# A change to a kernel

A Trainium2 kernel in raw Bass. Each change is traced through the code before it is run; then its result is given, and at the end why.

## The inputs

The reference program's inputs, by name, type and shape:

~~~text
x: float32 [4096, 128]
adj: float32 [4096, 4096]
L0_gnn_kernel: float32 [128, 128]
L0_gnn_bias: float32 [128]
L0_gnn_beta: float32 [4096]
L0_ffn_gamma: float32 [128]
L0_ffn_beta: float32 [128]
L0_ffn_Wr: float32 [128, 8]
L0_ffn_br: float32 [8]
L0_ffn_W1: float32 [8, 128, 256]
L0_ffn_b1: float32 [8, 256]
L0_ffn_W2: float32 [8, 256, 128]
L0_ffn_b2: float32 [8, 128]
L1_gnn_W: float32 [128, 128]
L1_gnn_B: float32 [128]
L1_ffn_Wg: float32 [128, 8]
L1_ffn_bg: float32 [8]
L1_ffn_bias: float32 [8]
L1_ffn_W1: float32 [8, 128, 256]
L1_ffn_b1: float32 [8, 256]
L1_ffn_W2: float32 [8, 256, 128]
L1_ffn_b2: float32 [8, 128]
~~~

## The kernel

This version passes the check below. Parts that the changes do not touch are left out, as marked.

~~~python
import concourse.bass as bass
from concourse import mybir
from contextlib import ExitStack
def gnn_moe_two_layers(nc, x_t, adj_t, kern0, bias0, beta_t, gamma, beta_ln, wr, br, w1a, b1a, w2a, b2a,
                       wm, bm, wg, bg, gate_bias, w1b, b1b, w2b, b2b, out):
    F32, F32R, U32 = mybir.dt.float32, mybir.dt.float32r, mybir.dt.uint32
    ALU, ACT = mybir.AluOpType, mybir.ActivationFunctionType
    P = 128
    N = adj_t.shape[0]
    D = kern0.shape[0]
    E = wr.shape[1]
    H = w1a.shape[1] // E
    HC = H // P
    T = N // P
    BK = 512
    NB = N // BK
    K4 = BK // P
    EPS = 1e-5
    G = 6
    NG = 5
    S1 = 3
    S2 = 5
    NF = 3
    Q = N // 4
    assert D == P and T == G * NG + 2 and NB == 8 and HC == 2 and E == 8
    CUTOFF = 1.0
    TINY = 1e-18
    ctx = ExitStack()
    with ctx:
        def sb(name, shape, dt=F32):
# ... lines 31 to 37 stand in the diff
        def at(name, offset, shape, dt=F32):
            return nc.alloc_sbuf_tensor_at(name, shape, dt, offset=offset)
        R_C = ARENA + TB
        R_R = R_C + NG * TB
        R_A = R_R + S2 * TB
        X = at("X", ARENA, [P, N])
        o = R_A + TB // 8 * 5
        seed = at("seed", o, [2 * E, E * P])
        o += E * P * 4
# ... lines 47 to 61 stand in the diff
        o = R_R + 3 * TB
        NP = 4
        hid = [at(f"hid{s}", o + s * HC * BB, [P, HC, BK]) for s in range(NP)]
        hlo = [at(f"hlo{s}", o + s * HC * BB, [P, HC, BK], F32R) for s in range(NP)]
        hhi = [at(f"hhi{s}", R_A + s * HC * BB, [P, HC, BK], F32R) for s in range(2)]
        XTh = [at(f"XTh{s}", R_A + (4 + s) * BB, [P, BK], F32R) for s in range(2)]
        XTl = [at(f"XTl{s}", R_A + (6 + s) * BB, [P, BK], F32R) for s in range(2)]
        o = R_R + 4 * TB
        XL = at("XL", o, [P, BK])
        XLe = at("XLe", o + BB, [P, BK])
        YS = at("YS", o + 2 * BB, [P, BK])
        AGS = at("AGS", o + 3 * BB, [P, BK])
        xT = at("xT", o + 4 * BB, [P, BK])
        xTe = at("xTe", o + 5 * BB, [P, BK])
        wT = [at(f"wT{s}", o + (6 + s) * BB, [2 * E, BK], F32R) for s in range(2)]
        WBY = E * H * 4
        W1h, W1l, W1raw, W2h, W2l, W2raw = [], [], [], [], [], []
        for L, o in ((0, R_R + TB), (1, R_C)):
            for name, hi, lo, raw, k in (("W1", W1h, W1l, W1raw, 0), ("W2", W2h, W2l, W2raw, 2)):
                hi.append(at(f"{name}h{L}", o + k * WBY, [P, E * H], F32R))
                lo.append(at(f"{name}l{L}", o + (k + 1) * WBY, [P, E * H], F32R))
                raw.append(at(f"{name}raw{L}", o + (k + 1) * WBY, [P, E * H]))
        sel = sb("sel", [2 * E, E * P], F32R)
        ident = sb("ident", [P, P])
        Kw = sb("Kw", [P, D])
        Wm = sb("Wm", [P, D])
        Bm = sb("Bm", [P, D])
        B0 = sb("B0", [P, D])
        Wrt = [sb("Wr", [P, E]), sb("Wg", [P, E])]
# ... lines 91 to 94 left out
        b1t = [sb("b1_0", [P, E * HC]), sb("b1_1", [P, E * HC])]
        b2r = [sb("b2r0", [2 * E, D]), sb("b2r1", [2 * E, D])]
        b2h = [sb("b2h0", [2 * E, D], F32R), sb("b2h1", [2 * E, D], F32R)]
        b2l = [sb("b2l0", [2 * E, D], F32R), sb("b2l1", [2 * E, D], F32R)]
        btile = sb("btile", [P, T])
        scl = sb("scl", [P, T])
# ... lines 101 to 107 left out
        xs = [sb(f"xs{s}", [P, D]) for s in range(2)]
# ... lines 109 to 113 left out
        mv = sb("mv", [P, T, 2])
        ve = sb("ve", [P, T])
        rs = sb("rs", [P, T])
        lg = sb("lg", [P, K4, E])
        mx = sb("mx", [P, K4, 8])
        ix = sb("ix", [P, K4, 8], U32)
        ixf = sb("ixf", [P, 2, K4])
        dm = sb("dm", [P, K4])
        ex = sb("ex", [P, K4])
        sm = sb("sm", [P, K4])
        wp = sb("wp", [P, 2, K4])
        oh = sb("oh", [P, 2, K4, E])
        wf = sb("wf", [P, K4, E])
# ... lines 127 to 139 stand in the diff
        loaded2 = [sem(f"loaded2_{s}") for s in range(S2)]
        consts = sem("consts")
        kw_ready = sem("kw_ready")
        smalls = sem("smalls")
        stats_done = sem("stats_done")
        aggr_done = sem("aggr_done")
        var_ready = sem("var_ready")
        rstd_ready = sem("rstd_ready")
        normed = sem("normed")
# ... lines 149 to 153 left out
        split1 = sem("split1")
        split2 = sem("split2")
# ... lines 156 to 160 left out
        lo1_ready = sem("lo1_ready")
        prod_a = sem("prod_a")
        prod1 = sem("prod1")
        loaded_c = sem("loaded_c")
        c_saved = sem("c_saved")
        c_restored = sem("c_restored")
        c_masked = sem("c_masked")
        c_log = sem("c_log")
        c_inverse = sem("c_inverse")
# ... lines 170 to 179 stand in the diff
        mp_ready = sem("mp_ready")
        mp_free = sem("mp_free")
        me_ready = sem("me_ready")
        me_free = sem("me_free")
        xh_ready = sem("xh_ready")
        xt_ready = sem("xt_ready")
        route = sem("route")
        gap_ready = sem("gap_ready")
# ... lines 188 to 191 left out
        hid_ready = sem("hid_ready")
# ... lines 193 to 203 left out
        prod2 = sem("prod2")
# ... lines 205 to 207 left out
        def blk(b):
            return bass.ds(b * BK, BK)
# ... lines 210 to 220 left out
        def blocks(eng, body):
# ... lines 222 to 226 left out
        def ahead_of(b, e, par, steps):
            if e + steps < E:
                return b, e + steps, par
            return None if last(b) else (b + 1, e + steps - E, 1 - par)
        def first(b):
            return isinstance(b, int) and b == 0
        def last(b):
            return isinstance(b, int) and b == NB - 1
# ... lines 235 to 241 stand in the diff
        for L, b2 in ((0, b2a), (1, b2b)):
            params += [(b2r[L][0:E, :], b2), (b2r[L][E:2 * E, :], b2)]
        PARAMS = len(params)
        block = ctx.enter_context(nc.Block())
        @block.sync
        def _(sp):
            def load_x(c):
                sp.dma_start(X[:, c * 8 * P:(c + 1) * 8 * P], x_t[:, c * 8 * P:(c + 1) * 8 * P]).then_inc(x_in[c], 16)
            def load1(t, s):
                sp.wait_ge(prod1, t + 1)
                sp.dma_start(ring1[s][:, :], adj_t[tile(t), :]).then_inc(loaded1[s], 16)
# ... lines 253 to 256 left out
            def group_loads1(g):
                sp.dma_start(C[:, bass.ds(g * N, N)], adj_t[tile(g * G + 1), :]).then_inc(loaded_c, 16)
                for k in range(1, G):
                    load1(g * G + (1 + k), (1 + k) % S1)
                    if first(g) and k == 2:
                        sp.dma_start(W1raw[0][:, :], w1a).then_inc(w_in[0], 16)
                        sp.dma_start(W2raw[0][:, :], w2a).then_inc(w_in[0], 16)
            group_loads1(0)
            with sp.Fori(1, NG) as g:
# ... lines 266 to 280 stand in the diff
            sp.wait_ge(me_free, NB * M_END[0])
            load2(6, 4)
            with sp.Fori(1, NG) as g:
                for k in range(1, G):
                    sp.wait_ge(prod2, g * G + (k - G + 3))
                    load2(g * G + (1 + k), k - 1)
            sp.dma_start(W1raw[1][:, :], w1b).then_inc(w_in[1], 16)
            sp.dma_start(W2raw[1][:, :], w2b).then_inc(w_in[1], 16)
            for s, t in ((0, 0), (1, T - 1)):
                sp.wait_ge(prod2, (NG - 1) * G + (s + 1) + 3)
                load2(t, s)
            def store(b):
                sp.wait_ge(me_free, me_no(1, b, 0) + 1)
                sp.dma_start(out[:, blk(b)], X[:, blk(b)]).then_inc(stored, 16)
            with sp.Fori(0, NB - 1) as b:
                store(b)
            store(NB - 1)
            sp.wait_ge(stored, 16 * NB)
        @block.gpsimd
        def _(pool):
            pool.memset(ident[:, :], 0.0).then_inc(consts, 1)
            pool.memset(seed[:, :], 0.0).then_inc(consts, 1)
            for s in range(2):
                pool.memset(xs[s][:, D - 1:D], 1.0).then_inc(consts, 1)
# ... lines 305 to 311 left out
            pool.affine_select(out=ident[:, :], in_=ident[:, :], compare_op=ALU.not_equal, fill=1.0, base=0,
                               pattern=[[-1, P]], channel_multiplier=1).then_inc(consts, 1)
            v = seed[:, :].rearrange("p (e q) -> p e q", q=P)
            for r in range(2):
                if r:
                    pool.wait_ge(consts, 11)
                pool.affine_select(out=v, in_=v, compare_op=ALU.not_equal, fill=1.0, base=-E * r,
                                   pattern=[[-1, E], [0, P]], channel_multiplier=1).then_inc(consts, 1)
            def first_powers(c):
# ... lines 321 to 329 stand in the diff
                pool.wait_ge(xs_f, t + 1)
                pool.wait_ge(prod1, t + 2)
                pool.tensor_tensor(X[:, tile(t)], X[:, tile(t)], B0[:, :], ALU.add).then_inc(biased, 1)
                pool.tensor_copy(xsh[s][:, :], xs[s][:, :]).then_inc(xs_h, 1)
# ... lines 334 to 354 stand in the diff
            def stage(L, b):
                pool.tensor_copy(AGS[:, :], AG[:, blk(b)]).then_inc(staged, 1)
            def end(b):
                pool.wait_ge(e_var, b + 1)
                pool.tensor_tensor(rse[:, :], vee[:, :], nhalf[:, 0:K4], ALU.pow).then_inc(e_rstd, 1)
            def gate_exp(L, b):
                pool.wait_ge(gap_ready, b + (NB * L + 1))
                pool.tensor_tensor(ex[:, :], euler[:, :], dm[:, :], ALU.pow).then_inc(exp_ready, 1)
            def low_hidden(L, b, e):
                n = expert_no(L, b, e)
                pool.wait_ge(hi_ready, n + 1)
                for c in range(HC):
                    pool.tensor_tensor(hlo[e % NP][:, c, :], hid[e % NP][:, c, :], hhi[e % 2][:, c, :].bitcast(F32),
                                       ALU.subtract).then_inc(lo_ready, 1)
            def experts(L):
                pool.wait_ge(evac_a[L], 1)
# ... lines 371 to 373 left out
                pool.wait_ge(evac_a[L], 4)
                pool.wait_ge(evac_v[L], 4)
# ... lines 376 to 379 left out
                def body(b, par):
                    for e in range(E):
# ... lines 382 to 388 left out
                        if e == 4 and L == 0 and not first(b):
# ... lines 390 to 401 left out
                    end(NB - 1)
            experts(0)
            def message(k, t, s):
                pool.wait_ge(prod2, k + 1)
                pool.tensor_copy(xs[s][:, :], MSG[:, tile(t)]).then_inc(msg_staged, 1)
            pool.wait_ge(me_free, NB * M_END[0])
            with pool.Fori(0, NG) as g:
                for k in range(G):
# ... lines 410 to 416 stand in the diff
            def settle():
                nc.vector.memset(scratch[:, :], 0.0)
            def norm_stats(n, src, factor, eps):
                settle()
                for k in range(K4):
                    ins = nc.vector.bn_stats(st[:, k, :], src(k))
                ins.then_inc(stats_done, 1)
                dve.wait_ge(stats_done, n + (N_FIRST + 1))
# ... lines 425 to 430 left out
            def normalise(n, src):
                dve.wait_ge(rstd_ready, n + (N_FIRST + 1))
                for k in range(K4):
                    ins = nc.vector.tensor_scalar(XL[:, k * P:(k + 1) * P], src(k), mv[:, k, 0:1], rs[:, k:k + 1],
# ... lines 435 to 446 left out
                dve.wait_ge(e_aggr, b + 1)
                nc.vector.tensor_scalar(vee[:, :], mve[:, :, 1], EPS, None, ALU.add).then_inc(e_var, 1)
            def end_normalise(b):
                dve.wait_ge(e_rstd, b + 1)
                for k in range(K4):
                    ins = nc.vector.tensor_scalar(XLe[:, k * P:(k + 1) * P], X[:, tile(b * K4 + k)], mve[:, k, 0:1],
                                                  rse[:, k:k + 1], ALU.subtract, ALU.mult)
                ins.then_inc(e_normed, 1)
# ... lines 455 to 460 stand in the diff
                    t = 8 * c + k
                    ins = nc.vector.bn_stats(st[:, k, :], X[:, t * P:(t + 1) * P])
                ins.then_inc(stats_done, 1)
                dve.wait_ge(stats_done, c + 1)
                for k in range(8):
                    ins = nc.vector.bn_aggr(mv[:, 8 * c + k, :], st[:, k, :])
                ins.then_inc(aggr_done, 1)
                dve.wait_ge(aggr_done, c + 1)
                nc.vector.tensor_scalar(ve[:, 8 * c:8 * c + 8], mv[:, 8 * c:8 * c + 8, 1], EPS, None,
                                        ALU.add).then_inc(var_ready, 1)
            def small_operands():
                dve.wait_ge(params_in, PARAMS * 16)
# ... lines 473 to 486 left out
            def prepare(t, s, xslot, arrivals, cached=None):
                if cached is None:
                    dve.wait_ge(loaded1[s], arrivals * 16)
                    block = ring1[s][:, tile(t)]
                else:
                    dve.wait_ge(loaded_c, cached * 16 + 16)
                    block = C[:, bass.ds(cached * N + t * P, P)]
                    nc.vector.tensor_copy(saved[:, :], block).then_inc(c_saved, 1)
                dve.wait_ge(prod1, t + 2)
                nc.vector.tensor_scalar(xs[xslot][:, 0:D - 1], X[:, bass.ds(t * P, D - 1)], mv[:, bass.ds(t, 1), 0],
# ... lines 497 to 499 left out
                nc.vector.scalar_tensor_tensor(block, ident[:, :], btile[:, bass.ds(t, 1)],
                                               block, ALU.mult, ALU.add).then_inc(tile_ready, 1)
            def low_tile(t, s, part, cached=None):
                c = slice(PARTS[part][0] * BK, PARTS[part][1] * BK)
                h = slice(c.start - NF * BK, c.stop - NF * BK)
                src = ring1[s][:, c] if cached is None else C[:, bass.ds(cached * N + c.start, c.stop - c.start)]
                dve.wait_ge(hi1_ready, t * 2 + (part + 1))
                nc.vector.tensor_tensor(lo1[s][:, c], src, hi1[:, h].bitcast(F32), ALU.subtract).then_inc(lo1_ready, 1)
            def cached_piece(g, k, half):
                if k == 1 and half == 0:
                    dve.wait_ge(prod1, g * G + (1 + 1 + S1))
                    nc.vector.tensor_copy(C[:, bass.ds(g * N + (g * G + 1) * P, P)], saved[:, :]).then_inc(c_restored, 1)
                    dve.wait_ge(c_restored, g + 1)
                if k in (1, 2):
                    v = C[:, bass.ds(g * N + (2 * (k - 1) + half) * Q, Q)]
                    nc.vector.scalar_tensor_tensor(v, v, CUTOFF, v, ALU.is_lt, ALU.mult).then_inc(c_masked, 1)
                if k in (4, 5):
                    if half == 0:
                        dve.wait_ge(c_inverse, g * 2 + (k - 3))
                    v = C[:, bass.ds(g * N + (2 * (k - 4) + half) * Q, Q)]
# ... lines 520 to 525 left out
            def group(g):
                for k in range(G):
                    t = 1 + k
                    cached = g if k == 0 else None
                    low_tile(g * G + t, t % S1, 0, cached)
                    low_tile(g * G + t, t % S1, 1, cached)
                    cached_piece(g, k, 0)
                    if first(g) and k == 4:
                        dve.wait_ge(rstd_ready, N_FIRST)
                    if k < G - 1:
                        prepare(g * G + (t + 1), (t + 1) % S1, (t + 1) % 2, arrival1(g, k + 1))
                    elif isinstance(g, int) and g == NG - 1:
                        prepare(T - 1, (T - 1) % S1, (T - 1) % 2, NG + 1)
                    else:
                        prepare(g * G + (t + 1), (t + 1) % S1, (t + 1) % 2, None, g + 1)
                    cached_piece(g, k, 1)
                    if first(g) and k in (1, 2):
                        first_stats(1 + k)
                    if first(g) and k == 3:
                        small_operands()
            group(0)
            with dve.Fori(1, NG - 1) as g:
                group(g)
# ... lines 549 to 559 stand in the diff
                n = expert_no(L, b, e)
                dve.wait_ge(acted, n * 2 + 6)
                dve.wait_ge(gb_ready, n + 1)
                h = hid[e % NP]
                nc.vector.tensor_tensor(h[:, :, :], h[:, :, :],
                                        GB.unsqueeze(1).to_broadcast([P, HC, BK]), ALU.mult).then_inc(gated, 1)
            def add_graph(L, b):
                u = mp_no(L, b, 0)
                dve.wait_ge(mp_ready, u + 1)
                if L == 0:
                    for k in range(K4):
                        t = b * K4 + k
                        ins = nc.vector.scalar_tensor_tensor(X[:, tile(t)], MP[:, k * P:(k + 1) * P],
                                                             scl[:, bass.ds(t, 1)], X[:, tile(t)], ALU.mult, ALU.add)
                else:
                    ins = nc.vector.tensor_tensor(X[:, blk(b)], MP, X[:, blk(b)], ALU.add)
# ... lines 576 to 585 left out
            def route_first(L, b):
# ... lines 587 to 589 left out
                nc.vector.tensor_tensor(lg[:, :, :], MP[:, 0:K4 * E].rearrange("p (k e) -> p k e", e=E),
# ... lines 591 to 608 left out
            def route_second(L, b):
# ... lines 610 to 613 left out
                nc.vector.reciprocal(wp[:, 0, :], sm[:, :]).then_inc(route, 1)
# ... lines 615 to 628 left out
            def add_experts(L, b):
                u = me_no(L, b, 0)
                dve.wait_ge(me_ready, u + 1)
                nc.vector.tensor_tensor(X[:, blk(b)], ME, X[:, blk(b)], ALU.add).then_inc(me_free, 1)
                if L == 0:
                    dve.wait_ge(me_free, u + 1)
                    end_stats(b)
            def message_out(b):
                dve.wait_ge(me_ready, me_no(0, b, 2) + 1)
                nc.vector.tensor_tensor(MSG[:, blk(b)].rearrange("p (k d) -> p k d", d=D),
                                        ME.rearrange("p (k d) -> p k d", d=D),
# ... lines 640 to 645 stand in the diff
                route_second(L, 0)
                for e in range(2):
                    gate_hidden(L, 0, e)
                def body(b, par):
                    ahead, behind = not last(b), not first(b)
                    for e in range(E):
                        if e == 0 and ahead:
                            add_graph(L, b + 1)
                        if e == 1 and ahead:
# ... lines 655 to 658 left out
                        if e == 2 and ahead:
                            low_part(L, b + 1, 1 - par)
                            route_first(L, b + 1)
                        if e == 3 and ahead:
                            route_second(L, b + 1)
                        if e == 4 and behind:
                            add_experts(L, b - 1)
                        if e == 5 and behind and L == 0:
                            end_normalise(b - 1)
# ... lines 668 to 677 stand in the diff
                nc.vector.scalar_tensor_tensor(ring[s][:, :], ring[s][:, :], CUTOFF, ring[s][:, :],
                                               ALU.is_lt, ALU.mult).then_inc(masked, 1)
            experts(0)
            def square_streamed(u, s):
                dve.wait_ge(inverse, u + 1)
                nc.vector.scalar_tensor_tensor(ring[s][:, :], ring[s][:, :], 2.0, ring[s][:, :],
                                               ALU.subtract, ALU.mult).then_inc(square, 1)
            def stream(g):
                for s in range(S2):
                    if not (first(g) and s == 0):
                        mask(g * S2 + s, s, g + 1)
                    if not (first(g) and s == 0):
                        square_streamed(g * S2 + (s - 1), (s - 1) % S2)
            stream(0)
            with dve.Fori(1, NG) as g:
                stream(g)
            for s in range(2):
                mask(NG * S2 + s, s, NG + 1)
                square_streamed(NG * S2 + s - 1, (s - 1) % S2)
            square_streamed(NG * S2 + 1, 1)
            dve.wait_ge(w_in[1], 32)
            nc.vector.tensor_copy(W2h[1][:, :], W2raw[1][:, :]).then_inc(split2, 1)
# ... lines 700 to 712 stand in the diff
            act.preload_act_table_set("natural_log_exp_and_others")
            act.wait_ge(consts, 9)
            def take_wait(i):
                nc.scalar.activation(scratch_a[:, i:i + 1], minus2[:, :], ACT.Copy)
            def high_tile(t, s, cached=None):
                act.wait_ge(tile_ready, t + 1)
                for part, (b0, b1) in enumerate(PARTS):
                    if part == 0:
                        act.wait_ge(prod_a, t + 1)
                    else:
                        act.wait_ge(prod1, t + S1)
                    n = (b1 - b0) * BK
                    if cached is None:
                        src = ring1[s][:, b0 * BK:b1 * BK]
                    else:
                        take_wait(part)
                        src = C[:, bass.ds(cached * N + b0 * BK, n)]
                    nc.scalar.activation(hi1[:, (b0 - NF) * BK:(b1 - NF) * BK], src, ACT.Copy).then_inc(hi1_ready, 1)
            def cached_log(g, h):
                act.wait_ge(c_masked, g * 4 + (2 * h + 2))
                take_wait(2 + h)
                v = C[:, bass.ds(g * N + h * 2 * Q, 2 * Q)]
                nc.scalar.activation(v, v, ACT.Ln, bias=tiny[:, :]).then_inc(c_log, 1)
            def cached_inverse(g, h):
                act.wait_ge(c_log, g * 2 + (h + 1))
                take_wait(4 + h)
                v = C[:, bass.ds(g * N + h * 2 * Q, 2 * Q)]
                nc.scalar.activation(v, v, ACT.Exp, scale=-1.0).then_inc(c_inverse, 1)
            def cached_exp(g):
                act.wait_ge(c_square, g * 4 + 4)
                take_wait(6)
                v = C[:, bass.ds(g * N, N)]
                nc.scalar.activation(v, v, ACT.Exp, scale=-2.0, bias=minus2[:, :]).then_inc(c_ready, 1)
            def group(g):
                for k in range(G):
                    high_tile(g * G + (1 + k), (1 + k) % S1, g if k == 0 else None)
                    if k == 0 and not first(g):
                        cached_exp(g - 1)
                    if k == 2:
                        cached_log(g, 0)
                    if k == 3:
                        cached_log(g, 1)
                        cached_inverse(g, 0)
                    if k == 4:
# ... lines 757 to 769 stand in the diff
                for c in range(HC):
                    act.wait_ge(hid_ready, n * 2 + (c + 1))
                    nc.scalar.activation(hid[e % NP][:, c, :], HB[e % 2][:, c, :], ACT.Gelu if L == 0 else ACT.Relu,
                                         bias=b1t[L][:, e * HC + c:e * HC + c + 1]).then_inc(acted, 1)
            def high_hidden(L, b, e):
                n = expert_no(L, b, e)
                act.wait_ge(gated, n + 3)
                act.wait_ge(w2_done, n + 3)
                nc.scalar.activation(hhi[e % 2][:, :, :], hid[e % NP][:, :, :], ACT.Copy).then_inc(hi_ready, 1)
            def transposed_rows(L, b, par):
                u = mp_no(L, b, 1)
                act.wait_ge(mp_ready, u + 1)
                if L == 0:
                    nc.scalar.activation(xT[:, :], MP, ACT.Identity, scale=gam[:, :], bias=bet[:, :]).then_inc(mp_free, 1)
                else:
                    nc.scalar.activation(xT[:, :], MP, ACT.Copy).then_inc(mp_free, 1)
                act.wait_ge(mp_free, u + 1)
                nc.scalar.activation(XTh[par][:, :], xT[:, :], ACT.Copy).then_inc(xh_ready, 1)
            def transposed_gates(L, b, par):
                act.wait_ge(mp_ready, mp_no(L, b, 3) + 1)
                nc.scalar.activation(wT[par][:, :], MP[0:2 * E, :], ACT.Copy).then_inc(mp_free, 1)
            def message_rows(b):
                act.wait_ge(me_ready, me_no(0, b, 1) + 1)
                nc.scalar.activation(xTe[:, :], ME, ACT.Copy).then_inc(me_free, 1)
            def invert_first(u, s):
                act.wait_ge(masked, u + 1)
                nc.scalar.activation(ring[s][:, :], ring[s][:, :], ACT.Ln, bias=tiny[:, :]).then_inc(logged, 1)
            def invert_second(u, s):
                act.wait_ge(logged, u + 1)
                nc.scalar.activation(ring[s][:, :], ring[s][:, :], ACT.Exp, scale=-1.0).then_inc(inverse, 1)
            def experts(L):
# ... lines 801 to 807 left out
                def body(b, par):
                    ahead, behind = not last(b), not first(b)
# ... lines 810 to 823 left out
                    nc.scalar.activation(YS[:, :], YB, ACT.Copy).then_inc(y_out, 1)
                blocks(act, body)
# ... lines 826 to 831 left out
            def sensitivity(u, s):
                act.wait_ge(square, u + 1)
                nc.scalar.activation(ring[s][:, :], ring[s][:, :], ACT.Exp, scale=-2.0,
                                     bias=minus2[:, :]).then_inc(f_ready, 1)
            def stream(g):
                for s in range(S2):
                    if not (first(g) and s == 0):
                        invert_first(g * S2 + s, s)
                        invert_second(g * S2 + s, s)
                    if not (first(g) and s == 0):
                        sensitivity(g * S2 + (s - 1), (s - 1) % S2)
            stream(0)
            with act.Fori(1, NG) as g:
                stream(g)
            for s in range(2):
                invert_first(NG * S2 + s, s)
# ... lines 848 to 856 stand in the diff
            pe.sem_inc(prod1, S1)
            pe.sem_inc(prod_a, 1)
            pe.sem_inc(w2_done, NP)
            pe.sem_inc(prod2, 2)
            def product(xslot, adj, start, stop):
# ... lines 862 to 874 stand in the diff
                    for b in range(b0, b1):
                        h = hi1[:, (b - NF) * BK:(b - NF + 1) * BK]
                        nc.tensor.matmul(bank[:, b, :], xsh[x][:, :], h, start=start, stop=False)
# ... lines 878 to 893 stand in the diff
                    pe.wait_ge(mp_free, mp_no(L, b, 0))
                for k in range(K4):
                    a = AGS[:, k * P:(k + 1) * P]
                    if L == 0:
                        ins = nc.tensor.matmul(MP[:, k * P:(k + 1) * P], a, Kw[:, :], start=True, stop=True)
                    else:
                        ins = nc.tensor.transpose(MP[:, k * P:(k + 1) * P], a, ident[:, :])
                ins.then_inc(mp_ready, 1)
            def transpose_rows(L, b):
                pe.wait_ge(normed, n_no(L, b) + 1)
                pe.wait_ge(mp_free, mp_no(L, b, 1))
                for k in range(K4):
                    ins = nc.tensor.transpose(MP[:, k * P:(k + 1) * P], XL[:, k * P:(k + 1) * P], ident[:, :])
                ins.then_inc(mp_ready, 1)
            def logits(L, b):
                pe.wait_ge(mp_free, mp_no(L, b, 2))
                for k in range(K4):
                    ins = nc.tensor.matmul(MP[:, k * E:(k + 1) * E], xT[:, k * P:(k + 1) * P], Wrt[L][:, :],
                                           start=True, stop=True)
                ins.then_inc(mp_ready, 1)
            def transpose_gates(L, b):
                pe.wait_ge(gates_ready, b + (NB * L + 1))
                pe.wait_ge(mp_free, mp_no(L, b, 3))
                for k in range(K4):
                    ins = nc.tensor.transpose(MP[0:2 * E, k * P:(k + 1) * P], wcat[:, k, :], ident[:, :])
# ... lines 919 to 927 stand in the diff
                ins.then_inc(me_ready, 1)
            def transpose_messages(b):
                pe.wait_ge(e_normed, b + 1)
                pe.wait_ge(me_free, me_no(0, b, 1))
                for k in range(K4):
                    ins = nc.tensor.transpose(ME[:, k * P:(k + 1) * P], XLe[:, k * P:(k + 1) * P], ident[:, :])
                ins.then_inc(me_ready, 1)
            def messages(b):
                pe.wait_ge(me_free, me_no(0, b, 2))
                for k in range(K4):
                    ins = nc.tensor.matmul(ME[:, k * P:(k + 1) * P], xTe[:, k * P:(k + 1) * P], Wm[:, :],
                                           start=True, stop=True)
                ins.then_inc(me_ready, 1)
            def up(L, b, e, par):
# ... lines 942 to 945 left out
                for c in range(HC):
                    pe.wait_ge(acted, n * 2 + (c + 1))
                    w = slice((e * HC + c) * P, (e * HC + c + 1) * P)
                    nc.tensor.matmul(HB[s][:, c, :], W1h[L][:, w], XTh[par][:, :], start=True, stop=False)
                    nc.tensor.matmul(HB[s][:, c, :], W1h[L][:, w], XTl[par][:, :], start=False, stop=False)
                    nc.tensor.matmul(HB[s][:, c, :], W1l[L][:, w], XTh[par][:, :], start=False,
                                     stop=True).then_inc(hid_ready, 1)
            def gate(L, b, e, par):
# ... lines 954 to 956 left out
                nc.tensor.matmul(GB, sel[:, e * P:(e + 1) * P], wT[par][:, :], start=True,
                                 stop=True).then_inc(gb_ready, 1)
            def output_bias(L, b, par):
                if not (first(b) and L == 0):
                    pe.wait_ge(y_out, b + NB * L)
                nc.tensor.matmul(YB, b2h[L][:, :], wT[par][:, :], start=True, stop=False)
                nc.tensor.matmul(YB, b2l[L][:, :], wT[par][:, :], start=False, stop=False)
            def down(L, b, e):
                n = expert_no(L, b, e)
                pe.wait_ge(hi_ready, n + 1)
                for c in range(HC):
                    w = slice((e * HC + c) * D, (e * HC + c + 1) * D)
                    nc.tensor.matmul(YB, W2h[L][:, w], hhi[e % 2][:, c, :], start=False, stop=False)
                    nc.tensor.matmul(YB, W2l[L][:, w], hhi[e % 2][:, c, :], start=False, stop=False)
                for c in range(HC):
                    pe.wait_ge(lo_ready, n * 2 + (c + 1))
                    w = slice((e * HC + c) * D, (e * HC + c + 1) * D)
                    ins = nc.tensor.matmul(YB, W2h[L][:, w], hlo[e % NP][:, c, :],
# ... lines 975 to 991 stand in the diff
                up(L, 0, 1, 0)
                gate(L, 0, 0, 0)
                up(L, 0, 2, 0)
                gate(L, 0, 1, 0)
                pe.wait_ge(split2, 2 * L + 2)
                def body(b, par):
                    ahead, behind = not last(b), not first(b)
                    for e in range(E):
# ... lines 1000 to 1022 left out
                blocks(pe, body)
# ... lines 1024 to 1031 left out
            def graph2_cached(g, start=False):
                pe.wait_ge(msg_staged, g * G + 1)
                for b in range(NB):
                    ins = nc.tensor.matmul(bank[:, b, :], xs[0][:, :], C[:, bass.ds(g * N + b * BK, BK)],
                                           start=start, stop=False)
                ins.then_inc(prod2, 1)
            def graph2_streamed(k, u, s, stop=False):
                pe.wait_ge(msg_staged, k + 1)
                pe.wait_ge(f_ready, u + 1)
                product(1 - s % 2, ring[s], False, stop).then_inc(prod2, 1)
            def group(g, start=False):
                graph2_cached(g, start)
                for s in range(S2):
                    graph2_streamed(g * G + (1 + s), g * S2 + s, s)
            group(0, start=True)
            with pe.Fori(1, NG) as g:
                group(g)
# ... lines 1049 to 1055 stand in the diff
           L1_ffn_W1, L1_ffn_b1, L1_ffn_W2, L1_ffn_b2):
    import numpy as np
    import concourse.bacc as bacc
    from concourse import mybir as mb
    from concourse.bass_utils import run_bass_kernel_spmd
    N, D = np.shape(x)
    P = 128
    def rows(a):
        return np.asarray(a).reshape(N // P, P, D).transpose(1, 0, 2).reshape(P, -1)
    def up(w):
        return np.asarray(w).transpose(1, 0, 2).reshape(D, -1)
# ... lines 1067 to 1069 left out
    ins = {
        "x_t": rows(x), "adj_t": np.asarray(adj).T, "kern0": L0_gnn_kernel, "bias0": L0_gnn_bias,
        "beta_t": np.asarray(L0_gnn_beta).reshape(N // P, P).T,
        "gamma": np.asarray(L0_ffn_gamma).reshape(D, 1), "beta_ln": np.asarray(L0_ffn_beta).reshape(D, 1),
        "wr": L0_ffn_Wr, "br": L0_ffn_br, "w1a": up(L0_ffn_W1), "b1a": chunks(L0_ffn_b1),
        "w2a": chunks(L0_ffn_W2), "b2a": L0_ffn_b2, "wm": L1_gnn_W, "bm": L1_gnn_B,
        "wg": L1_ffn_Wg, "bg": L1_ffn_bg, "gate_bias": L1_ffn_bias, "w1b": up(L1_ffn_W1),
# ... lines 1077 to 1080 left out
    for name, a in ins.items():
        a = np.ascontiguousarray(a)
        arrays[f"in_{name}"] = a
        args.append(nc.dram_tensor(f"in_{name}", a.shape, mb.dt.from_np(a.dtype), kind="ExternalInput").ap())
    args.append(nc.dram_tensor("out_x", (P, N), mb.dt.float32, kind="ExternalOutput").ap())
# ... lines 1086 to 1088 left out
    return got.reshape(P, N // P, D).transpose(1, 0, 2).reshape(N, D)
~~~

## The check

Each version is built for the chip and then run in the instruction-level simulator with its race detector on. The run must end, and the outputs must be finite and agree with the reference within bounds. A version can fail by a data race, a semaphore race, a deadlock, NaN or inf, wrong values, a read of memory that it has not written, or a refusal by the build. The simulator fills memory that was never written with NaN and refuses most reads of bytes that still belong to an earlier tile. The race detector takes semaphore waits and drains, with what follows from them, as order. Queue order serves between TensorE's matmuls and transposes, except in the row-tile case below; on another engine it does not order a compute instruction's write after an earlier compute instruction's read, whatever the distance. It also counts as data races, when nothing orders them, two engines on one PSUM bank and 32-partition quadrant, reads included; two matmuls from different row tiles of one tiling mode into one bank and quadrant; and two Pool instructions in which different Q7 cores both read or both write the same 16 partitions, the cores being counted from each operand's start partition. A wait on an engine's compute instruction covers its earlier compute instructions. Most reads of SBUF or PSUM bytes last written under another tensor's name are refused, padding included.

## Change 1, to the kernel above

~~~diff
--- before.py
+++ after.py
@@ -31,7 +31,6 @@
             return ctx.enter_context(nc.sbuf_tensor(name, shape, dt))
         def sem(name):
             return ctx.enter_context(nc.semaphore(name))
-        sums_row = nc.dram_tensor("sums_row", (1, N), F32, kind="Internal").ap()
         TB = N * 4
         ARENA = (nc.sbuf_base + 31) // 32 * 32
         sb("arena", [P, (1 + NG + S2 + 1) * N + 8])
@@ -47,15 +46,14 @@
         saved = at("saved", o, [P, P])
         xsh = [at(f"xsh{s}", o + (1 + s) * P * 4, [P, D], F32R) for s in range(2)]
         xsl = [at("xsl0", o + 3 * P * 4, [P, D], F32R), sb("xsl1", [P, D], F32R)]
-        sums = at("sums", R_R + 4 * TB + 2 * BK * 4, [T, P])
         Klast = at("Klast", R_C + (NG - 1) * TB, [P, D])
         C = at("C", R_C, [P, NG * N])
-        ring = [at(f"ring{s}", R_R + s * TB, [P, N]) for s in range(1, S2)]
-        ring.insert(0, at("ring0", R_A, [P, N]))
+        R3, R4 = R_R + 3 * TB, R_R + 4 * TB
+        ring = [at(f"ring{s}", o, [P, N]) for s, o in enumerate((R_R + TB, R_A, R_R + 2 * TB, R3, R4))]
         AG = at("AG", R_R, [P, N])
         MSG = at("MSG", R_R, [P, N])
-        ring1 = [at("ring1_0", R_R, [P, N]), ring[3], ring[4]]
-        lo1 = [at(f"lo1_{s}", R_R + k * TB, [P, N], F32R) for s, k in enumerate((0, 3, 4))]
+        ring1 = [at(f"ring1_{s}", o, [P, N]) for s, o in enumerate((R_R, R3, R4))]
+        lo1 = [at(f"lo1_{s}", o, [P, N], F32R) for s, o in enumerate((R_R, R3, R4))]
         hi1 = at("hi1", R_A, [P, (NB - NF) * BK], F32R)
         PARTS = ((NF, NF + 2), (NF + 2, NB))
         BB = BK * 4
@@ -127,13 +125,14 @@
         wh = sb("wh", [P, K4, E], F32R)
         wcat = sb("wcat", [P, K4, 2 * E])
         bank = ctx.enter_context(nc.psum_tensor("bank", [P, 8, BK], F32))
-        HB = [bank[:, 2 * s:2 * s + 2, :] for s in range(2)]
-        YB = bank[:, 4, :]
-        GB = bank[:, 5, :]
-        MP = bank[:, 6, :]
-        ME = bank[:, 7, :]
+        MP = bank[:, 0, :]
+        ME = bank[:, 1, :]
+        YB = bank[:, 2, :]
+        GB = bank[:, 3, :]
+        HB = [bank[:, 4 + 2 * s:6 + 2 * s, :] for s in range(2)]
         x_in = [sem(f"x_in{c}") for c in range(4)]
         beta_in = sem("beta_in")
+        b0_in = sem("b0_in")
         params_in = sem("params_in")
         w_in = [sem("w_in0"), sem("w_in1")]
         loaded1 = [sem(f"loaded1_{s}") for s in range(S1)]
@@ -170,10 +169,9 @@
         c_square = sem("c_square")
         c_ready = sem("c_ready")
         biased = sem("biased")
+        bank_done = [sem("bank_done0"), sem("bank_done1")]
         evac_a = [sem("evac_a0"), sem("evac_a1")]
         evac_v = [sem("evac_v0"), sem("evac_v1")]
-        sums_out = sem("sums_out")
-        sums_in = sem("sums_in")
         sums_ready = sem("sums_ready")
         scl_ready = sem("scl_ready")
         staged = sem("staged")
@@ -235,7 +233,7 @@
         def arrival1(g, k):
             return (None, g * 2 + 1, g * 2 + 2, g + 1, g * 2 + 2, g * 2 + 3)[k]
         params = [(Kw[:, :], kern0), (Klast[:, :], kern0[D - 1:D, :].partition_broadcast(P)), (Wm[:, :], wm), (Bm[:, :], bm.partition_broadcast(P)),
-                  (B0[:, :], bias0.partition_broadcast(P)), (Wrt[0][:, :], wr), (Wrt[1][:, :], wg),
+                  (Wrt[0][:, :], wr), (Wrt[1][:, :], wg),
                   (brt[0][:, :], br.partition_broadcast(P)), (brt[1][:, :], bg.partition_broadcast(P)),
                   (gb_bc[:, :], gate_bias.partition_broadcast(P)), (gam[:, :], gamma), (bet[:, :], beta_ln),
                   (b1t[0][:, :], b1a), (b1t[1][:, :], b1b)]
@@ -266,15 +264,11 @@
                 sp.wait_ge(prod1, g * G + (1 + 1))
                 group_loads1(g)
             load1(T - 1, (T - 1) % S1)
-            sp.wait_ge(evac_a[0], 4)
-            sp.wait_ge(evac_v[0], 4)
-            sp.dma_start(sums_row[:, :], AG[D - 1:D, :]).then_inc(sums_out, 16)
-            sp.wait_ge(sums_out, 16)
-            sp.dma_start(sums[:, :], sums_row[0, :].rearrange("(t p) -> t p", p=P)).then_inc(sums_in, 16)
             def load2(t, s):
                 sp.dma_start(ring[s][:, :], adj_t[tile(t), :]).then_inc(loaded2[s], 16)
+            sp.wait_ge(hid_ready, HC * E * NB)
+            load2(2, 0)
             sp.wait_ge(w2_done, NP + E * NB)
-            load2(2, 0)
             load2(3, 1)
             load2(4, 2)
             load2(5, 3)
@@ -321,9 +315,7 @@
                 pool.wait_ge(var_ready, c + 1)
                 pool.tensor_tensor(rs[:, 8 * c:8 * c + 8], ve[:, 8 * c:8 * c + 8], nhalf[:, :],
                                    ALU.pow).then_inc(rstd_ready, 1)
-            def split(L, hi, lo, raw, done):
-                pool.wait_ge(w_in[L], 32)
-                pool.tensor_copy(hi[:, :], raw[:, :]).then_inc(done, 1)
+            def split_low(L, hi, lo, raw, done):
                 pool.wait_ge(done, 2 * L + 1)
                 pool.tensor_tensor(lo[:, :], raw[:, :], hi[:, :].bitcast(F32), ALU.subtract).then_inc(done, 1)
             def stationary(t, s):
@@ -334,21 +326,19 @@
                 pool.wait_ge(xs_h, t + 1)
                 pool.tensor_tensor(xsl[s][:, :], xs[s][:, :], xsh[s][:, :].bitcast(F32), ALU.subtract).then_inc(xs_ready, 1)
             first_powers(0)
-            pool.wait_ge(params_in, PARAMS * 16)
+            pool.wait_ge(b0_in, 16)
             stationary(0, 0)
             first_powers(1)
             for k in range(G):
                 stationary(1 + k, (1 + k) % 2)
                 if k in (1, 2):
                     first_powers(1 + k)
-                if k == 4:
-                    split(0, W1h[0], W1l[0], W1raw[0], split1)
-                if k == 5:
-                    split(0, W2h[0], W2l[0], W2raw[0], split2)
             with pool.Fori(1, NG) as g:
                 for k in range(G):
                     stationary(g * G + (1 + k), (1 + k) % 2)
+            split_low(0, W1h[0], W1l[0], W1raw[0], split1)
             stationary(T - 1, (T - 1) % 2)
+            split_low(0, W2h[0], W2l[0], W2raw[0], split2)
             def power(n):
                 pool.wait_ge(var_ready, n + (N_FIRST + 1))
                 pool.tensor_tensor(rs[:, 0:K4], ve[:, 0:K4], nhalf[:, 0:K4], ALU.pow).then_inc(rstd_ready, 1)
@@ -410,7 +400,9 @@
                     message(g * G + k, g * G + (1 + k), k % 2)
             message(T - 2, 0, 0)
             message(T - 1, T - 1, 1)
-            split(1, W1h[1], W1l[1], W1raw[1], split1)
+            pool.wait_ge(w_in[1], 32)
+            pool.tensor_copy(W1h[1][:, :], W1raw[1][:, :]).then_inc(split1, 1)
+            split_low(1, W1h[1], W1l[1], W1raw[1], split1)
             experts(1)
         @block.vector
         def _(dve):
@@ -455,6 +447,10 @@
             def X_rows(b):
                 return lambda k: X[:, tile(b * K4 + k)]
             dve.sem_inc(gated, 2)
+            def evacuate(L):
+                for b in range(4, NB):
+                    dve.wait_ge(bank_done[L], b + 1)
+                    nc.vector.tensor_copy(AG[:, b * BK:(b + 1) * BK], bank[:, b, :]).then_inc(evac_v[L], 1)
             def first_stats(c):
                 dve.wait_ge(x_in[c], 16)
                 for k in range(8):
@@ -549,11 +545,10 @@
             group(NG - 1)
             low_tile(T - 1, (T - 1) % S1, 0)
             low_tile(T - 1, (T - 1) % S1, 1)
-            dve.wait_ge(prod1, T + S1)
-            for b in range(7, 3, -1):
-                nc.vector.tensor_copy(AG[:, b * BK:(b + 1) * BK], bank[:, b, :]).then_inc(evac_v[0], 1)
+            evacuate(0)
+            v = ME.rearrange("p (k d) -> p k d", d=D)
             dve.wait_ge(sums_ready, 1)
-            nc.vector.reciprocal(scl[:, :], ME[:, 0:T]).then_inc(scl_ready, 1)
+            nc.vector.reciprocal(scl[:, 0:K4], v[:, :, D - 1]).then_inc(scl_ready, 1)
             dve.wait_ge(scl_ready, 1)
             dve.wait_ge(biased, T)
             def gate_hidden(L, b, e):
@@ -640,6 +635,11 @@
                                         Bm[:, :].unsqueeze(1).to_broadcast([P, K4, D]), ALU.add).then_inc(me_free, 1)
             def experts(L):
                 add_graph(L, 0)
+                if L == 0:
+                    dve.wait_ge(sums_ready, 2)
+                    v = bank[:, 1:, :].rearrange("p b (k d) -> p b k d", d=D)
+                    nc.vector.reciprocal(scl[:, K4:T].rearrange("p (b k) -> p b k", k=K4),
+                                         v[:, :, :, D - 1]).then_inc(scl_ready, 1)
                 normalise(n_no(L, 0), X_rows(0))
                 low_part(L, 0, 0)
                 route_first(L, 0)
@@ -668,10 +668,11 @@
                         if e == 7 and behind and L == 0:
                             message_out(b - 1)
                 blocks(dve, body)
+                if L == 0:
+                    mask(0, 0, 1)
                 add_experts(L, NB - 1)
                 if L == 0:
                     end_normalise(NB - 1)
-                    mask(0, 0, 1)
                     message_out(NB - 1)
             def mask(u, s, arrivals):
                 dve.wait_ge(loaded2[s], arrivals * 16)
@@ -700,13 +701,12 @@
             dve.wait_ge(split2, 3)
             nc.vector.tensor_tensor(W2l[1][:, :], W2raw[1][:, :], W2h[1][:, :].bitcast(F32),
                                     ALU.subtract).then_inc(split2, 1)
-            dve.wait_ge(prod2, T + 2)
-            for b in range(7, 3, -1):
-                nc.vector.tensor_copy(AG[:, b * BK:(b + 1) * BK], bank[:, b, :]).then_inc(evac_v[1], 1)
+            evacuate(1)
             experts(1)
         @block.scalar
         def _(act):
             act.dma_start(btile[:, :], beta_t).then_inc(beta_in, 16)
+            act.dma_start(B0[:, :], bias0.partition_broadcast(P)).then_inc(b0_in, 16)
             for dst, src in params:
                 act.dma_start(dst, src).then_inc(params_in, 16)
             act.sem_inc(acted, 4)
@@ -757,13 +757,18 @@
                         cached_inverse(g, 1)
             high_tile(0, 0)
             group(0)
+            act.wait_ge(w_in[0], 32)
+            nc.scalar.activation(W1h[0][:, :], W1raw[0][:, :], ACT.Copy).then_inc(split1, 1)
+            nc.scalar.activation(W2h[0][:, :], W2raw[0][:, :], ACT.Copy).then_inc(split2, 1)
             with act.Fori(1, NG) as g:
                 group(g)
             high_tile(T - 1, (T - 1) % S1)
             cached_exp(NG - 1)
-            act.wait_ge(prod1, T + S1)
-            for b in range(4):
-                nc.scalar.activation(AG[:, b * BK:(b + 1) * BK], bank[:, b, :], ACT.Copy).then_inc(evac_a[0], 1)
+            def evacuate(L):
+                for b in range(4):
+                    act.wait_ge(bank_done[L], b + 1)
+                    nc.scalar.activation(AG[:, b * BK:(b + 1) * BK], bank[:, b, :], ACT.Copy).then_inc(evac_a[L], 1)
+            evacuate(0)
             def hidden(L, b, e):
                 n = expert_no(L, b, e)
                 act.wait_ge(w2_done, n + 1)
@@ -848,9 +853,7 @@
                 invert_second(NG * S2 + s, s)
                 sensitivity(NG * S2 + s - 1, (s - 1) % S2)
             sensitivity(NG * S2 + 1, 1)
-            act.wait_ge(prod2, T + 2)
-            for b in range(4):
-                nc.scalar.activation(AG[:, b * BK:(b + 1) * BK], bank[:, b, :], ACT.Copy).then_inc(evac_a[1], 1)
+            evacuate(1)
             experts(1)
         @block.tensor
         def _(pe):
@@ -862,13 +865,17 @@
                 for b in range(NB):
                     ins = nc.tensor.matmul(bank[:, b, :], xs[xslot][:, :], adj[:, b * BK:(b + 1) * BK],
                                            start=start, stop=stop)
+                    if stop:
+                        ins.then_inc(bank_done[1], 1)
                 return ins
             def graph1(t, s, x, start=False, stop=False, cached=None):
                 pe.wait_ge(tile_ready, t + 1)
                 for b in range(NF):
                     src = (ring1[s][:, b * BK:(b + 1) * BK] if cached is None
                            else C[:, bass.ds(cached * N + b * BK, BK)])
-                    nc.tensor.matmul(bank[:, b, :], xs[x][:, :], src, start=start, stop=stop)
+                    ins = nc.tensor.matmul(bank[:, b, :], xs[x][:, :], src, start=start, stop=stop)
+                    if stop:
+                        ins.then_inc(bank_done[0], 1)
                 pe.wait_ge(xs_ready, t + 1)
                 for part, (b0, b1) in enumerate(PARTS):
                     pe.wait_ge(lo1_ready, t * 2 + (part + 1))
@@ -878,16 +885,22 @@
                         nc.tensor.matmul(bank[:, b, :], xsl[x][:, :], h, start=False, stop=False)
                         ins = nc.tensor.matmul(bank[:, b, :], xsh[x][:, :], lo1[s][:, b * BK:(b + 1) * BK],
                                                start=False, stop=stop)
-                    ins.then_inc(prod_a if part == 0 else prod1, 1)
+                        if stop:
+                            ins.then_inc(bank_done[0], 1)
+                    if not stop:
+                        ins.then_inc(prod_a if part == 0 else prod1, 1)
             graph1(0, 0, 0, start=True)
             with pe.Fori(0, NG) as g:
                 for k in range(G):
                     t = 1 + k
                     graph1(g * G + t, t % S1, t % 2, cached=g if k == 0 else None)
             graph1(T - 1, (T - 1) % S1, (T - 1) % 2, stop=True)
-            def row_sums():
-                pe.wait_ge(sums_in, 16)
-                nc.tensor.transpose(ME[:, 0:T], sums[:, :], ident[0:T, 0:T]).then_inc(sums_ready, 1)
+            def row_sums(blocks, banks):
+                for b, i in zip(blocks, banks):
+                    for k in range(K4):
+                        ins = nc.tensor.transpose(bank[:, i, k * P:(k + 1) * P],
+                                                  AG[:, b * BK + k * P:b * BK + (k + 1) * P], ident[:, :])
+                ins.then_inc(sums_ready, 1)
             def graph_rows(L, b):
                 pe.wait_ge(staged, b + (NB * L + 1))
                 if not (first(b) and L == 0):
@@ -919,9 +932,7 @@
                 ins.then_inc(mp_ready, 1)
             def transpose_output(L, b):
                 pe.wait_ge(y_out, b + (NB * L + 1))
-                if first(b) and L == 0:
-                    pe.wait_ge(scl_ready, 1)
-                else:
+                if not (first(b) and L == 0):
                     pe.wait_ge(me_free, me_no(L, b, 0))
                 for k in range(K4):
                     ins = nc.tensor.transpose(ME[:, k * P:(k + 1) * P], YS[:, k * P:(k + 1) * P], ident[:, :])
@@ -975,17 +986,20 @@
                                            start=False, stop=(e == E - 1 and c == HC - 1))
                 ins.then_inc(w2_done, 1)
             def experts(L):
-                pe.wait_ge(evac_v[L], 2)
-                if L == 0:
+                pe.wait_ge(evac_a[L], 2)
+                if L == 0:
+                    row_sums([0], [1])
                     pe.wait_ge(kw_ready, 1)
                 graph_rows(L, 0)
-                if L == 0:
-                    pe.wait_ge(evac_v[0], 4)
-                    row_sums()
+                pe.wait_ge(evac_a[L], 4)
+                pe.wait_ge(evac_v[L], 4)
+                if L == 0:
+                    pe.wait_ge(scl_ready, 1)
+                    row_sums(range(1, NB), range(1, NB))
                 transpose_rows(L, 0)
                 logits(L, 0)
-                pe.wait_ge(evac_a[L], 4)
-                pe.wait_ge(evac_v[L], 4)
+                if L == 0:
+                    pe.wait_ge(scl_ready, 2)
                 pe.wait_ge(split1, 2 * L + 2)
                 up(L, 0, 0, 0)
                 transpose_gates(L, 0)
@@ -1049,7 +1063,9 @@
             for s in range(2):
                 pe.wait_ge(msg_staged, T - 1 + s)
                 pe.wait_ge(f_ready, NG * S2 + s + 1)
-                product(s, ring[s], False, s == 1).then_inc(prod2, 1)
+                ins = product(s, ring[s], False, s == 1)
+                if s == 0:
+                    ins.then_inc(prod2, 1)
             experts(1)
 def kernel(x, adj, L0_gnn_kernel, L0_gnn_bias, L0_gnn_beta, L0_ffn_gamma, L0_ffn_beta, L0_ffn_Wr, L0_ffn_br,
            L0_ffn_W1, L0_ffn_b1, L0_ffn_W2, L0_ffn_b2, L1_gnn_W, L1_gnn_B, L1_ffn_Wg, L1_ffn_bg, L1_ffn_bias,
~~~

### Trace

1. The hunks in order.
- `sums_row` DRAM scratch and `sums` removed.
- `ring` becomes offsets R_R+TB, R_A, R_R+2·TB, R3, R4. `ring1` and `lo1` keep R_R, R3, R4, now under their own names.
- PSUM: MP, ME, YB, GB move to banks 0 to 3, HB to banks 4 to 7.
- New `b0_in` and `bank_done[0..1]`; `sums_out` and `sums_in` removed. `B0` leaves `params`.
- SP: the sums DMAs go, and `load2(2, 0)` follows `hid_ready`.
- Pool: `split` becomes `split_low`, moved after the loop; `params_in` becomes `b0_in`.
- DVE: per-bank `evacuate`, two reciprocals, `mask(0, 0, 1)` earlier.
- ACT: loads B0, rounds W1h and W2h after group 0, evacuates per bank.
- PE: `bank_done` increments, fewer `prod` increments, `row_sums` as transposes of AG.

2. Do counts still reach their waits? `prod1` starts at 3 and now gains 31, reaching 34. The largest printed wait is `act.wait_ge(prod1, t + S1)` at t=31, which is 34; Pool's `t + 2` is 33. `prod_a` is 1+31=32 against `t + 1`=32. `prod2` is 2+30+1=33 against `message`'s k+1=32. All are met without the last product. The old waits T+S1 and T+2 went with the change.

3. `bank_done[0]`: the stopping `graph1` increments for b=0,1,2 in the NF loop (one full matmul each), then 3,4, then 5,6,7. So value b+1 means bank b is complete, since matmuls finish in program order. ACT waits 1 to 4, DVE 5 to 8. `product` increments `bank_done[1]` in the same order, and only with stop=True; its caller then adds no `prod2`, so no instruction gets two increments.

4. Does early evacuation overwrite live bytes? AG is at R_R, shared with `ring1_0` and `lo1_0`. The last tile is 31, with 31%3=1, so it sits in R3. Tile 30 used R_R, and its matmuls precede `bank_done` 1. Its ACT and DVE reads precede those matmuls through `hi1_ready` and `lo1_ready`. In layer 1 AG covers MSG; Pool's last MSG read comes before `msg_staged`, which PE awaited with `T - 1 + s`. AGS in R4 is written after `evac_a` 1; R4's last users, tile 29 in layer 0 and ring4 in layer 1, are earlier on PE. The bytes are dead in each case.

5. PSUM while evacuating: the last product writes bank b+1 or higher as ACT reads bank b; ACT has 0 to 3 and DVE 4 to 7. No bank is shared at one time.

6. `row_sums([0], [1])`: after `pe.wait_ge(evac_a[L], 2)`, AG block 0 is written and banks 0 and 1 are read out. It now precedes `kw_ready`; is `ident` ready? DVE reads `ident` in every `prepare`, whose `tile_ready` PE has awaited, so the ordering follows from that chain. The output is [128 nodes, d] at k·128, and column D-1 is AG's row 127, the product with the ones column `xs[..., D-1]`. DVE reads `v[:, :, D - 1]`, [128,4], into `scl[:, 0:4]`: one PSUM input, SBUF output, legal on VectorE.

7. The second call writes banks 1 to 7. Bank 1's earlier reader is covered by `pe.wait_ge(scl_ready, 1)`; banks 2 to 7 by `evac_a` 4 and `evac_v` 4. MP in bank 0 holds `graph_rows` for `add_graph(0, 0)` and is untouched. DVE then waits for `sums_ready` 2 and reads [128,7,4] with steps 512 and 128 into scl 4 to 31; block b, tile k lands at 4b+k, the wanted index. The Trainium skill's advanced-details page allows one instruction to read several PSUM banks.

8. What may touch banks 1 to 7 during that read? PE's next work, `transpose_rows` and `logits`, writes only bank 0. `pe.wait_ge(scl_ready, 2)` stands before `up`, so HB, GB, YB and ME follow it. The removed wait in `transpose_output` is thereby replaced. For layer 1, both evac counts of 4 precede `up`.

9. DVE has no wait on its own `scl_ready` 2 before `add_graph(0, 1)` reads scl[4]. The Trainium skill's VectorE page says queue order alone does not make a same-engine read-after-write safe. The chain is: reciprocal, then `normalise` on DVE (PE waits for `normed`), then PE `transpose_rows`, ACT rows, PE `logits`, `mp_ready`, and back to DVE in `route_first`, whose wait is in left-out lines; the gate path gives the same through `gb_ready` in `gate_hidden`, since `gates_ready` and wT precede it. A wait on a later DVE instruction covers the reciprocal. Ordered before block 1 is added.

10. Ring moves: WBY=8·256·4=8192 bytes and TB=16384, so W1h0 and W1l0 fill exactly ring0. `hid_ready` ≥ 2·8·8=128 is the last `up` of layer 0, so their readers are finished. ring1 over hhi, XTh and XTl, ring2 over W2 and ring3 over hid all follow `w2_done` 4+64; Pool's reads of hhi are covered by `lo_ready`. ring4 keeps its `me_free` wait.

11. Could the earlier `mask(0, 0, 1)` deadlock? It needs load2(2,0), hence `hid_ready` 128. DVE has already run every `gate_hidden`, whose `acted` required those ups. Nothing SP awaits before that load depends on `add_experts(0, 7)`. It also only advances `masked`. The name `mask` is defined before `experts(0)` is called.

12. Weight splitting: ACT waits `w_in[0]` 32; SP issues both loads in group 0 at k==2, independently of ACT's group 1. ACT raises split1 and split2 to 1, Pool waits 1 and raises them to 2; PE waits 2. Pool overwrites raw with lo only after ACT's read of raw. Layer 1: Pool's own copy makes split1 3, the wait is 3, the result 4; split2 goes 3 and 4 on DVE. R_R+TB to R_R+3·TB is unused by the first phase.

13. Params: Pool's printed use is B0, covered by `b0_in` 16. `PARAMS` is recomputed. Other parameters are awaited by DVE in `small_operands`, from which `kw_ready` presumably comes, though those lines are left out. Klast is consumed in group 0, well before C's group 4 is loaded at `prod1` 26.

14. Weighing: no printed line yields a fault. The riskiest new access is DVE's seven-bank reciprocal against PE's reuse of banks 1 to 7, closed by `pe.wait_ge(scl_ready, 2)` before `up`. Next is the early AG write over R_R, closed by the last tile sitting in R3. Residual doubt lies in left-out lines that might await a dropped count. The forecast is a pass.

Verdict before the run: it passes the check (chance of passing: 82 in 100).

### Result

The version passed the check.

## Why change 1 passed

A near version failed with a data race:

~~~text
RaceCondition: Single-core race (core 0)
READ(scl) without proper synchronization with prior op WRITE(scl) which is DVE instruction #258, but this READ is only synchronized with DVE instructions through #253.
Prior Instruction I-1657 : DVE Reciprocal wait:S[sums_ready]>=1 out=[dt.float32@scl_set:[[32, 128], [1, 4]]] in=[dt.float32@bank_set+639:[[4096, 128], [128, 4]]]  update:S[scl_ready]++1
[cut]
~~~

From that version to this one:

~~~diff
--- before.py
+++ after.py
@@ -550,4 +550,5 @@
             dve.wait_ge(sums_ready, 1)
             nc.vector.reciprocal(scl[:, 0:K4], v[:, :, D - 1]).then_inc(scl_ready, 1)
+            dve.wait_ge(scl_ready, 1)
             dve.wait_ge(biased, T)
             def gate_hidden(L, b, e):
~~~

The place that could most easily have broken is DVE reading its own result. The first reciprocal writes `scl[:, 0:K4]`, and soon after `add_graph(0, 0)` uses `scl[:, bass.ds(t, 1)]` as a per-partition scalar. `dve.wait_ge(scl_ready, 1)` after the reciprocal keeps this right.

No other printed wait there does. `biased` comes from Pool. `mp_ready` for block 0 comes from `graph_rows`, which PE issues before its own `pe.wait_ge(scl_ready, 1)`.

The near version lacks only that DVE line. Its message names the reciprocal I-1657 (DVE #258; input `bank_set+639` = 512 + 127, bank 1's column D-1) and says the read is synchronized only through #253. The reader is cut; likely it is the first `scalar_tensor_tensor` of `add_graph(0, 0)`.

The message fits the rule on the Trainium skill's VectorE page: queue order does not make a same-engine read-after-write safe, and a scalar operand is one of the cases measured stale there.

The second reciprocal needs no DVE wait of its own. PE's `pe.wait_ge(scl_ready, 2)` precedes `up`, and `gate_hidden` waits for `acted`, which follows `up`, before `add_graph(0, 1)` reads columns 4 to 7. The same PE wait keeps banks 1 to 7 from being rewritten during that seven-bank read.

On a chip. No chip run of this version is shown, and a pass in the simulator leaves that open.

The trace in hindsight. Steps 7 to 9 close the new seven-bank read and the second reciprocal. The trace did not examine the first reciprocal's read by `add_graph(0, 0)`, the pair the near version's race most likely concerns: step 9 asks only about `scl_ready` 2, and the DVE wait for 1 is never credited. So its reasons are incomplete. Step 9's chain partly leans on left-out lines of `route_first`; the printed `dve.wait_ge(acted, n * 2 + 6)` in `gate_hidden` closes it directly. Step 13 guesses at `kw_ready` and at where `Klast` is consumed. The pass settles, for the simulator, the doubt in step 14 about left-out lines awaiting a dropped count.

To carry over. When a change rewrites how a VectorE instruction produces a per-partition scalar that VectorE soon reads, check each producer separately for a semaphore wait, direct or through another engine, that covers it before its first read.
